# A change to a kernel

A Trainium2 kernel in raw Bass. Each change is traced through the code before it is run; then its result is given, and at the end why.

## The inputs

The reference program's inputs, by name, type and shape:

~~~text
x: float32 [4, 512, 256]
ctx_1024: float32 [4, 512, 256]
itok_BxS2_4_31999: int32 [4, 512]
ctxb_2048x64: float32 [4, 512, 64]
mask_1xS2_bf0: bool [1, 512]
L0_xattn_m_norm_w: float32 [256]
L0_xattn_in_proj_w: float32 [256, 1288]
L0_xattn_conv_w: float32 [768, 4]
L0_xattn_conv_b: float32 [768]
L0_xattn_dt_bias: float32 [8]
L0_xattn_A_log: float32 [8]
L0_xattn_D_skip: float32 [8]
L0_xattn_gnorm_w: float32 [512]
L0_xattn_out_proj_w: float32 [512, 256]
L0_xattn_ca_ln_w: float32 [256]
L0_xattn_ca_ln_b: float32 [256]
L0_xattn_Wq: float32 [256, 256]
L0_xattn_Wk: float32 [256, 256]
L0_xattn_Wv: float32 [256, 256]
L0_xattn_Wo: float32 [256, 256]
L1_xattn_W_q: float32 [256, 128]
L1_xattn_W_k: float32 [256, 128]
L1_xattn_W_v: float32 [256, 128]
L1_xattn_W_o: float32 [128, 256]
L1_xattn_w1: float32 [256, 256]
L1_xattn_b1: float32 [256]
L1_xattn_w2: float32 [256, 256]
L1_xattn_b2: float32 [256]
L2_xattn_q_norm_g: float32 [256]
L2_xattn_q_norm_b: float32 [256]
L2_xattn_kv_norm_g: float32 [256]
L2_xattn_kv_norm_b: float32 [256]
L2_xattn_Wq: float32 [256, 256]
L2_xattn_Wk: float32 [256, 256]
L2_xattn_Wv: float32 [256, 256]
L2_xattn_Wo: float32 [256, 256]
L2_xattn_bo: float32 [256]
L3_xattn_A: float32 [64, 64]
L3_xattn_Bmat: float32 [256, 64]
L3_xattn_Cmat: float32 [64, 256]
L3_xattn_W_in: float32 [256, 256]
L3_xattn_b_in: float32 [256]
L3_xattn_W_qkv: float32 [768, 256]
L3_xattn_b_qkv: float32 [768]
L3_xattn_W_o: float32 [256, 256]
L3_xattn_b_o: float32 [256]
L3_xattn_W_prog: float32 [256, 64]
L3_xattn_b_prog: float32 [256]
L3_xattn_g1: float32 [256]
L3_xattn_beta1: float32 [256]
L3_xattn_g2: float32 [256]
L3_xattn_beta2: float32 [256]
~~~

## The kernel

This version passes the check below. Parts that the changes do not touch are left out, as marked.

~~~python
from contextlib import ExitStack
import numpy as np
import concourse.bass as bass
from concourse import mybir
F32 = mybir.dt.float32
BF16 = mybir.dt.bfloat16
I32 = mybir.dt.int32
ALU = mybir.AluOpType
ACT = mybir.ActivationFunctionType
AX = mybir.AxisListType.X
P = 128
NB = 4
T = 512
D = 256
KD = D // P
NCH = T // P
NT = NB * NCH
EPS = 1e-5
DI = 512
NST = 128
HM = 8
HP = DI // HM
XBC = DI + 2 * NST
XG = XBC // P
CONV = 4
S3 = 64
class Layer:
    def __init__(self, name, heads, dh, kgroup, vcol):
        self.name, self.heads, self.dh = name, heads, dh
        self.width = heads * dh
        self.groups = self.width // P
        self.scale = float(dh) ** -0.5
        self.quads = heads // 4
        self.kgroup, self.vcol = kgroup, vcol
    def key_group(self, q):
        return q if self.dh == 32 else q // 2
    def head(self, q, g):
        return 4 * q + g if self.dh == 32 else 8 * (q // 2) + 2 * g + q % 2
L0 = Layer("L0", 8, 32, 0, 0)
L1 = Layer("L1", 8, 16, 2, 256)
L2 = Layer("L2", 16, 16, 3, 384)
L3 = Layer("L3", 8, 32, 5, 640)
LAYERS = (L0, L1, L2, L3)
KG = sum(l.groups for l in LAYERS)
VW = sum(l.width for l in LAYERS)
STAGES = [(c, li, b) for c in range(NCH) for li in range(4) for b in range(NB)]
NS = len(STAGES)
QUADS = [(G, q) for G, (c, li, b) in enumerate(STAGES) for q in range(LAYERS[li].quads)]
NQ = len(QUADS)
TURN = NQ // NCH
FIRST_QUAD = [min(i for i, (g, _) in enumerate(QUADS) if g == G) for G in range(NS)]
OCTETS = [(G, w) for G, (c, li, b) in enumerate(STAGES) for w in range(LAYERS[li].quads // 2)]
OCTET_AT = {gw: o for o, gw in enumerate(OCTETS)}
def last_quad(G):
    return FIRST_QUAD[G] + LAYERS[STAGES[G][1]].quads - 1
def turn_side(G):
    c, li, b = STAGES[G]
    return c * NB + b + 1
SCAN_FIRST = 15
SCAN_AT = {}
for _c in range(1, NCH):
    _ticks = range(4 * TURN * _c + SCAN_FIRST, 4 * TURN * (_c + 1))
    for _j in range(P):
        SCAN_AT[_ticks[_j * len(_ticks) // P]] = (_c - 1, _j)
def pack_plan():
    sizes = [
        ("ident", P), ("neghalf", 1), ("inv512", 1),
        ("wk0", KD * 256), ("wv0", KD * 256), ("wk1", KD * 128), ("wv1", KD * 128),
        ("wk2", KD * 256), ("wv2", KD * 256), ("wk3", KD * 256), ("wv3", KD * 256),
        ("wprog3", 256), ("bprog3", 256),
        ("kvg2", KD), ("kvb2", KD), ("g31", KD), ("b31", KD), ("bk3", KD), ("bv3", 256),
        ("tri_le", P), ("tri_gt", P), ("ones", P),
        ("inw", KD * 1288), ("mnorm", KD), ("gnorm", 4), ("convw", XG * CONV), ("convb", XG),
        ("dtb", HM), ("alog", HM), ("dskip", HM), ("outw", 4 * 256),
        ("wq0", KD * 256), ("wo0", KD * 256), ("lng0", KD), ("lnb0", KD),
        ("wq1", KD * 128), ("wo1", 256), ("w1", KD * 256), ("w2", KD * 256), ("b1", KD), ("b2", 256),
        ("wq2", KD * 256), ("wo2", 2 * 256), ("qg2", KD), ("qb2", KD), ("bo2", 256),
        ("wq3", KD * 256), ("wo3", KD * 256), ("bq3", KD), ("bo3", 256),
        ("win3", KD * 256), ("bin3", KD), ("bmat3", KD * S3), ("g32", KD), ("b32", KD),
        ("at3", S3), ("cmat3", 256),
        ("eyeb", NB), ("half16", 2),
    ]
    plan, at = {}, 0
    for name, n in sizes:
        plan[name] = (at, n)
        at += n
    return plan, at
PLAN, NPACK = pack_plan()
CUTS = [0, PLAN["tri_le"][0], PLAN["wq0"][0], NPACK]
def after_steps(li):
    step = dict(rd=0, rdT=1, on=2, wo=2, add=3)
    step.update({0: dict(tp=3), 1: dict(f_tp=3, f_xT=4, f_h=4, bias=5, f_relu=5, f_o=5, stats=6, nrm=7, tp=7),
                 2: dict(gelu=4, stats=5, nrm=6, tp=6), 3: dict(bias=2, stats=3, nrm=4, tp=4)}[li])
    tp = step["tp"]
    step.update(xT=tp + 1, q=tp + 1, qT=tp + 2, u_hT=tp + 2, u_u=tp + 2, u_out=tp + 3)
    return step
NEXT = 5
def next_steps(since, tp):
    return dict(stats=since, nrm=since + 1, tp=tp, xT=tp + 1, q=tp + 1, qT=tp + 2)
CHAINS_AT = {}
for _o, (_G, _w) in enumerate(OCTETS):
    CHAINS_AT.setdefault(2 * (FIRST_QUAD[_G] + 2 * _w + 2), []).append(_o)
BEFORE = 12
class Chain:
    def __init__(self, body):
        self.body = body
        self.step = next(body, None)
    def go_on(self, last):
        while self.step is not None and self.step <= last:
            self.step = next(self.body, None)
    def finish(self):
        self.go_on(1000)
def build(nc, x, ctx_in, probs, maskf, pack, kd, vd, out):
    with ExitStack() as stack:
        def sb(name, shape, dt=F32):
            return stack.enter_context(nc.sbuf_tensor(name, shape, dt))
        sems = {}
        def sem(name):
            if name not in sems:
                sems[name] = stack.enter_context(nc.semaphore(name))
            return sems[name]
        W = sb("W", [P, NPACK])
        def w(name, parts=None):
            a, n = PLAN[name]
            v = W[:, a:a + n]
            return v if parts is None else v.rearrange("p (k n) -> p k n", k=parts)
        def col(name, i):
            a, n = PLAN[name]
            return W[:, a + i:a + i + 1]
        def wide(ap, n):
            return ap.unsqueeze(2).to_broadcast([P, ap.shape[1], n])
        RES = sb("RES", [P, NT, D])
        res_by_b = RES[:, :, :].rearrange("p (c b) d -> p c b d", b=NB)
        CX = sb("CX", [P, NT, D])
        UTraw = sb("UT", [P, (T + 1) * NB])
        SSraw = sb("SS", [P, T * NB])
        R2 = sb("R2", [P, P + 1, NB])
        th3 = sb("th3", [S3, NB])
        UT = UTraw[0:S3, :].rearrange("p (t b) -> p t b", b=NB)
        SS = SSraw[0:S3 + NB, :].rearrange("p (t b) -> p t b", b=NB)
        m_rows = sb("m_rows", [P, T], BF16)
        ones_b = sb("ones_b", [P, P], BF16)
        at2 = sb("at2", [P, P])
        cm = sb("cm", [S3 + NB, D])
        pmT = sb("pmT", [S3, NB])
        negA = sb("negA", [P, HM])
# ... lines 147 to 154 left out
            def __init__(self, ap):
                self.ap, self.used = ap, 0
            def take(self, n):
                self.used += n
                assert self.used <= self.ap.shape[1]
                return self.ap[:, self.used - n:self.used]
        late = Carve(W[:, CUTS[2]:])
        KS = [late.take(KG * P).rearrange("p (g n) -> p g n", g=KG) for _ in range(2)]
        VS = [late.take(VW) for _ in range(2)]
# ... lines 164 to 172 left out
        NX = a1.take(NCH * D).rearrange("p (c d) -> p c d", c=NCH)
        NF = 4
# ... lines 175 to 180 left out
        XT = [(arena[:, 17920:18944] if b == 0 else CX[:, (b - 1) * NCH:b * NCH, :].rearrange("p a d -> p (a d)")
# ... lines 182 to 186 left out
            def __init__(self, at, seg, i):
                self.y, self.y2, self.xdt, self.zt, self.xr, self.xw, uT = (at.take(DI) for _ in range(7))
                self.uT = uT.rearrange("p (k n) -> p k n", k=4)
                self.seg = seg.rearrange("p (h n) -> p h n", h=HM)
                self.dec = sb(f"dec{i}", [P, 3, HM])
                self.BG = sb(f"BG{i}", [P, 2, P])
                self.st = sb(f"stm{i}", [P, 4])
        seg0 = a2.take(HM * P)
        seg1 = a2.take(HM * P)
        rooms = [Room(Carve(W[:, PLAN["wk0"][0]:PLAN["wprog3"][0]]), seg0, 0), Room(a2, seg1, 1)]
        dAm = sb("dAm", [P, HM, P])
        a3 = Carve(arena[:, :])
        kroom = Carve(W[:, PLAN["wk0"][0]:PLAN["kvg2"][0]])
        Ks = [kroom.take(KD * T).rearrange("p (g t) -> p g t", g=KD) for _ in range(4)]
        Vs = [a3.take(NCH * D).rearrange("p (k n) -> p k n", k=NCH) for _ in range(4)]
        PT = a3.take(8 * NCH * P).rearrange("p (u k n) -> p u k n", u=8, k=NCH)
        Pr = a3.take(4 * T).rearrange("p (u n) -> p u n", u=4)
        xrow = [a3.take(D) for _ in range(NB)]
        qT = [a3.take(4 * P).rearrange("p (q n) -> p q n", q=4) for _ in range(NB)]
        nrm = [a3.take(D) for _ in range(2)]
        xT = [a3.take(KD * P).rearrange("p (k n) -> p k n", k=KD) for _ in range(2)]
        hT = [a3.take(KD * P).rearrange("p (k n) -> p k n", k=KD) for _ in range(2)]
        orows = [a3.take(D) for _ in range(2)]
        oT = [a3.take(4 * P).rearrange("p (q n) -> p q n", q=4) for _ in range(2)]
        rdw = a3.take(2 * P)
        ov = [a3.take(2 * P) for _ in range(2)]
        ps = stack.enter_context(nc.psum_tensor("ps", [P, 8, 512], F32))
        bank = [[ps[:, 4 * s + i, :] for i in range(4)] for s in range(2)]
        psT = ps[:, 4, :]
        psX = [ps[:, 5, :], ps[:, 6, :]]
        psR = ps[:, 7, :]
        ident = w("ident")
        side = [[ps[:, 3 * s + i, :] for i in range(3)] for s in range(2)]
        item = [ps[:, 6, :], ps[:, 7, :]]
        def item_of(k, j):
            b, at = divmod(k, NCH)
            return None if at == 0 else (b, 2 * (at - 1) + j)
        def number(bg):
            return bg[0] * XG + bg[1]
        block = stack.enter_context(nc.Block())
        class Chains:
            def __init__(self, chain_of):
                self.chain_of = chain_of
                self.active = [(Chain(chain_of(None, b)), 5 * (b // 2) - BEFORE) for b in range(NB)]
            def at(self, h):
                for o in CHAINS_AT.get(h, ()):
                    self.active.append((Chain(self.chain_of(o, STAGES[OCTETS[o][0]][2])), h))
                for chain, since in self.active:
                    chain.go_on(h - since)
                self.active = [(chain, since) for chain, since in self.active if chain.step is not None]
        BEFORE_FIRST, AFTER_LAST = range(-BEFORE, 0), range(2 * NQ + 2, 2 * NQ + 14)
        @block.sync
        def _(sp):
            def load_ctx(b):
                sp.dma_start(CX[:, b * NCH:(b + 1) * NCH, :], ctx_in[b].rearrange("(k p) d -> p k d", p=P)
                             ).then_inc(sem(f"cin{b}"), 16)
            def load_x(b):
                sp.dma_start(res_by_b[:, :, b, :], x[b].rearrange("(k p) d -> p k d", p=P)).then_inc(sem(f"xin{b}"), 16)
            load_ctx(0)
            sp.dma_start(W[:, CUTS[0]:CUTS[1]], pack[:, CUTS[0]:CUTS[1]]).then_inc(sem("par0"), 16)
            load_x(0)
            sp.dma_start(W[:, CUTS[1]:CUTS[2]], pack[:, CUTS[1]:CUTS[2]]).then_inc(sem("par1"), 16)
            load_ctx(1)
            load_x(1)
            sp.dma_start(pb, probs.rearrange("b (k p) s -> p b k s", p=P)).then_inc(sem("pb_in"), 16)
            for b in range(2, NB):
                load_ctx(b)
                load_x(b)
            for k in range(NT):
                b, kt = divmod(k, NCH)
                sp.wait_ge(sem("c_dve"), k + 1)
                sp.dma_start(kd[b, :, :, kt * P:(kt + 1) * P], KS[k % 2]).then_inc(sem(f"c_st{k % 2}"), 16)
                sp.dma_start(vd[b, :, kt, :], VS[k % 2]).then_inc(sem(f"c_st{k % 2}"), 16)
                if k == 3:
                    sp.wait_ge(sem("mod_dve"), 6)
                    for i in range(3):
                        for g in range(4):
                            sp.dma_start(m_rows[32 * g + i:32 * g + i + 1, :], m_part[0:1, i, :]).then_inc(sem("mask_rows"), 16)
            for s in range(2):
                sp.wait_ge(sem(f"c_st{s}"), 32 * NT // 2)
            sp.dma_start(W[:, CUTS[2]:CUTS[3]], pack[:, CUTS[2]:CUTS[3]]).then_inc(sem("par_late"), 16)
            sp.wait_ge(sem("m_x1"), NT)
            for G, (c, li, b) in enumerate(STAGES):
                l = LAYERS[li]
                if G >= 4:
                    sp.wait_ge(sem("u_pv"), last_quad(G - 4) + 1)
                sp.dma_start(Ks[G % 4][:, 0:l.groups, :], kd[b, :, l.kgroup:l.kgroup + l.groups, :]
                             ).then_inc(sem(f"k_in{G % 4}"), 16)
                sp.dma_start(Vs[G % 4][:, :, 0:l.width], vd[b, :, :, l.vcol:l.vcol + l.width]
                             ).then_inc(sem(f"v_in{G % 4}"), 16)
            for i in range((NCH - 1) * NB):
                sp.wait_ge(sem("o_row"), i + 1)
                c, b = divmod(i, NB)
                sp.dma_start(out[b, c * P:(c + 1) * P, :], RES[:, i, :]).then_inc(sem("o_out"), 16)
            for b in range(NB):
                sp.wait_ge(sem("o_row"), (NCH - 1) * NB + b + 1)
                sp.dma_start(out[b, T - P:, :], RES[:, (NCH - 1) * NB + b, :]).then_inc(sem("o_out"), 16)
            sp.wait_ge(sem("o_out"), 16 * NT)
        @block.gpsimd
        def _(pool):
# ... lines 287 to 294 left out
            def root(dst, src, name, n):
                pool.wait_ge(sem(f"{name}_ve"), n)
                nc.gpsimd.tensor_tensor(dst, src, w("neghalf"), ALU.pow).then_inc(sem(f"{name}_rs"), 1)
            pool.wait_ge(sem("par0"), 16)
            def x_root(b):
                pool.wait_ge(sem("x_ve"), b + 1)
                nc.gpsimd.tensor_tensor(stx[:, 2, b, :], stx[:, 1, b, :], w("neghalf").to_broadcast([P, NCH]),
                                        ALU.pow).then_inc(sem("x_rs"), 1)
            def sum_probs():
                pool.wait_ge(sem("pb_in"), 16)
                nc.gpsimd.tensor_tensor(pbs, pb[:, :, 0, :], pb[:, :, 1, :], ALU.add).then_inc(sem("mod_pb"), 1)
                for i in range(2, NCH):
                    pool.wait_ge(sem("mod_pb"), i - 1)
                    nc.gpsimd.tensor_tensor(pbs, pbs, pb[:, :, i, :], ALU.add).then_inc(sem("mod_pb"), 1)
            def c_root(k):
                root(st[k % 2][:, 9:10], st[k % 2][:, 8:9], "c", k + 1)
            c_root(0)
            c_root(1)
            x_root(0)
            for k in range(NT):
                if k + 2 < NT:
                    c_root(k + 2)
                if k % NCH == NCH - 1 and k + 1 < NT:
                    x_root(k // NCH + 1)
                if k == 0:
                    sum_probs()
                if k == 4:
                    pool.wait_ge(sem("mod_mm"), 1)
                    pool.memset(Hst[:, :, :], 0.0).then_inc(sem("zeroed"), 1)
            for k in range(NT):
                root(rooms[k % 2].st[:, 2:3], rooms[k % 2].st[:, 1:2], "m2", k + 1)
            pool.wait_ge(sem("m_x1"), NT)
            pool.memset(UT[:, 0, :], 0.0).then_inc(sem("zeroed"), 1)
            def norm(kind, n, i):
                root(st[i][:, 9:10], st[i][:, 8:9], kind, n)
            def chain_of(o, b):
                if o is None:
                    yield next_steps(0, 1)["stats"]
                    norm("pre", b + 1, b % 2)
                    return
                G, wq = OCTETS[o]
                c, li, _ = STAGES[G]
                if LAYERS[li].quads != 2 * (wq + 1):
                    return
                n, step = turn_side(G), after_steps(li)
                if li:
                    yield step["stats"]
                    norm({1: "L2", 2: "L3", 3: "u"}[li], n, b % 2)
                if li == 3 and c + 1 < NCH:
                    yield next_steps(NEXT, 7)["stats"]
                    norm("pre", n + NB, b % 2)
            chains = Chains(chain_of)
            for h in range(-BEFORE, 2 * NQ + 14):
                chains.at(h)
        @block.scalar
        def _(act):
            act.wait_ge(sem("par0"), 16)
            def ctx_ev(k):
                X, s = side[k % 2], k % 2
                act.wait_ge(sem("c_tpn"), k + 1)
                if k >= 2:
                    act.wait_ge(sem("c_proj"), 4 * (k - 1))
                nc.scalar.copy(cT[s][0].rearrange("p k n -> p (k n)"), X[0][:, 0:D])
                for i, (g, bb) in ((1, ("kvg2", "kvb2")), (2, ("g31", "b31"))):
                    for kk in range(KD):
                        ins = nc.scalar.activation(cT[s][i][:, kk, :], X[0][:, D + kk * P:D + (kk + 1) * P], ACT.Identity,
                                                   bias=col(bb, kk), scale=col(g, kk))
                ins.then_inc(sem("c_ev"), 1)
            def ctx_keys(k):
                X, s = side[k % 2], k % 2
                act.wait_ge(sem("c_proj"), 4 * k + 2)
                if k >= 2:
                    act.wait_ge(sem(f"c_st{s}"), 32 * (k // 2))
                nc.scalar.copy(KS[s][:, 3:5, :], X[2][:, 0:D].rearrange("p (g n) -> p g n", g=2))
                for g in range(2):
                    nc.scalar.activation(KS[s][:, 5 + g, :], X[2][:, D + g * P:D + (g + 1) * P],
                                         ACT.Identity, bias=col("bk3", g))
            def ctx_values(k):
                act.wait_ge(sem("c_proj"), 4 * k + 3)
                nc.scalar.copy(VS[k % 2][:, 0:384], side[k % 2][0][:, 0:384]).then_inc(sem("c_act"), 1)
            def keep_xT(b):
                act.wait_ge(sem("xt_tp"), 2 * b + 1)
                if b == 0:
                    act.wait_ge(sem("par1"), 16)
                    act.wait_ge(sem("zeroed"), 2)
                nc.scalar.activation(XT[b][:, 0, :], item[0], ACT.Identity, scale=col("mnorm", 0)).then_inc(sem("xt_act"), 1)
            def keep_item(k, j):
                if item_of(k, j) is None:
                    return
                f = number(item_of(k, j))
                act.wait_ge(sem("m_in"), f + 1)
                if f >= NF:
                    act.wait_ge(sem("m_silu"), f - NF + 1)
                g = f % XG
                nc.scalar.copy(xpad[f % NF][:, CONV - 1:], item[j])
                nc.scalar.activation(acc[f % NF], item[j], ACT.Identity, bias=col("convb", g),
                                     scale=col("convw", g * CONV + CONV - 1)).then_inc(sem("m_fa"), 1)
            def silu(k, j):
                if item_of(k, j) is None:
                    return
                f = number(item_of(k, j))
                b, g = divmod(f, XG)
                act.wait_ge(sem("m_fc"), (f + 1) * (CONV - 1))
                if f == (NB - 1) * XG:
                    act.wait_ge(sem("mask_rows"), 16 * 12)
                nc.scalar.activation(xc[b][:, g, :], acc[f % NF], ACT.Silu).then_inc(sem("m_silu"), 1)
# ... lines 401 to 422 left out
            def masked_dA(k):
                for h in range(HM):
                    ins = nc.scalar.activation(dAm[:, h, :], w("tri_le"), ACT.Identity, scale=dts[:, 11, k, h:h + 1])
                ins.then_inc(sem("m_dAm"), 1)
# ... lines 427 to 477 left out
            def evac_xT(name, n, i, g=None, bias=None):
                act.wait_ge(sem(f"{name}_xtp"), n)
                src = psX[i]
                if g is None:
                    nc.scalar.copy(xT[i].rearrange("p k n -> p (k n)"), src[:, 0:D]).then_inc(sem(f"{name}_xT"), 1)
                else:
                    for kk in range(KD):
                        ins = nc.scalar.activation(xT[i][:, kk, :], src[:, kk * P:(kk + 1) * P], ACT.Identity,
                                                   bias=col(bias, kk), scale=col(g, kk))
                    ins.then_inc(sem(f"{name}_xT"), 1)
            def queries(l, n, b, step):
# ... lines 489 to 493 left out
                if l is L3:
                    for gi in range(2):
                        ins = nc.scalar.activation(qT[b][:, gi, :], psX[i][:, D + gi * P:D + (gi + 1) * P], ACT.Identity,
                                                   bias=bq3[:, gi:gi + 1], scale=l.scale)
                else:
                    src = psX[i][:, D:D + l.width]
                    if l is L0:
                        ins = nc.scalar.activation(qT[b][:, 0:l.quads, :].rearrange("p q n -> p (q n)"), src, ACT.Copy,
                                                   scale=l.scale)
                    else:
                        for e in range(2):
                            ins = nc.scalar.activation(qT[b][:, e:l.quads:2, :], src.rearrange("p (g n) -> p g n", g=l.groups),
# ... lines 506 to 541 left out
                act.wait_ge(sem("u_u"), n)
                nc.scalar.copy(UT[:, c * P + 1:(c + 1) * P + 1, b], psX[i][0:S3, 0:P]).then_inc(sem("u_out"), 1)
                if c + 1 < NCH:
                    yield from queries(L0, n + NB, b, next_steps(NEXT, 7))
            def tanh_step(c, j):
                n = c * P + j
                act.wait_ge(sem("r_z"), n + 1)
                if n:
                    act.wait_ge(sem("r_r"), n)
                nc.scalar.activation(th3[:, :], psR[0:S3, NB * j:NB * (j + 1)], ACT.Tanh,
                                     scale=0.5).then_inc(sem("r_th"), 1)
            def weights_of(Q, a):
                u = 4 * Q + a
                act.wait_ge(sem("u_mx"), 3 * Q + min(a, 2) + 1)
                if Q:
                    act.wait_ge(sem("u_tp"), u - 3)
                nc.scalar.activation(Pr[:, a, :], ps[:, a, :], ACT.Exp, bias=nmax[:, u % 32:u % 32 + 1],
                                     accum_out=den[:, u % 32:u % 32 + 1]).then_inc(sem("u_exp"), 1)
            def keep_turned(Q, a):
                act.wait_ge(sem("u_tp"), 4 * Q + a + 1)
                if Q >= 2:
                    act.wait_ge(sem("u_pv"), Q - 1)
                nc.scalar.copy(PT[:, (4 * Q + a) % 8, :, :].rearrange("p k n -> p (k n)"), psT
                               ).then_inc(sem("u_ev_act"), 1)
            def keep_values(Q):
                G, q = QUADS[Q]
                o = OCTET_AT[G, q // 2]
                l = LAYERS[STAGES[G][1]]
                if l.dh == 16 and q % 2:
                    return
                act.wait_ge(sem("u_pv"), Q + 1)
                if o >= 2:
                    act.wait_ge(sem("on"), o - 1)
                if l.dh == 16:
                    nc.scalar.activation(ov[o % 2][:, 0:P], psT[:, 0:P], ACT.Identity,
                                         scale=col("half16", 0)).then_inc(sem("u_cv"), 1)
                else:
                    nc.scalar.copy(ov[o % 2][:, q % 2 * P:(q % 2 + 1) * P], psT[:, 0:P]).then_inc(sem("u_cv"), 1)
            def scan(i):
                if i in SCAN_AT:
                    tanh_step(*SCAN_AT[i])
            chains = Chains(chain_of)
            for h in BEFORE_FIRST:
                chains.at(h)
            for Q in range(NQ + 1):
                if Q:
                    keep_turned(Q - 1, 2)
                scan(4 * Q - 1)
                if Q:
                    keep_turned(Q - 1, 3)
                scan(4 * Q)
                if Q < NQ:
                    weights_of(Q, 0)
                if Q:
                    keep_values(Q - 1)
                scan(4 * Q + 1)
                if Q < NQ:
                    weights_of(Q, 1)
                chains.at(2 * Q)
                chains.at(2 * Q + 1)
                if Q < NQ:
                    weights_of(Q, 2)
                scan(4 * Q + 2)
                if Q < NQ:
                    weights_of(Q, 3)
            scan(4 * NQ + 3)
            for h in AFTER_LAST:
                chains.at(h)
            act.wait_ge(sem("e_half"), 1)
            for j in range(P):
                act.wait_ge(sem("e_z"), j + 1)
                nc.scalar.activation(R2[0:S3, j + 1, :], psR[0:S3, NB * j:NB * (j + 1)], ACT.Silu).then_inc(sem("e_r"), 1)
        @block.vector
        def _(dve):
            def mask_parts():
                nc.vector.tensor_scalar(m_tmp[:, 0, :], m_row[:, :].bitcast(I32), -1e9, None, ALU.mult).then_inc(sem("mod_dve"), 1)
                dve.wait_ge(sem("mod_dve"), 1)
                nc.vector.tensor_copy(m_part[:, 0, :], m_tmp[:, 0, :]).then_inc(sem("mod_dve"), 1)
                dve.wait_ge(sem("mod_dve"), 2)
                nc.vector.tensor_tensor(m_tmp[:, 1, :], m_tmp[:, 0, :], m_part[:, 0, :], ALU.subtract).then_inc(sem("mod_dve"), 1)
                dve.wait_ge(sem("mod_dve"), 3)
                nc.vector.tensor_copy(m_part[:, 1, :], m_tmp[:, 1, :]).then_inc(sem("mod_dve"), 1)
                dve.wait_ge(sem("mod_dve"), 4)
                nc.vector.tensor_tensor(m_tmp[:, 2, :], m_tmp[:, 1, :], m_part[:, 1, :], ALU.subtract).then_inc(sem("mod_dve"), 1)
                dve.wait_ge(sem("mod_dve"), 5)
                nc.vector.tensor_copy(m_part[:, 2, :], m_tmp[:, 2, :]).then_inc(sem("mod_dve"), 1)
            def mod_rows():
                dve.wait_ge(sem("mod_mm"), 2)
                nc.vector.tensor_tensor(cm[S3:, :], item[0][S3:S3 + NB, 0:D], w("bprog3")[S3:S3 + NB, :],
                                        ALU.add).then_inc(sem("mod_dve"), 1)
            own = dict(stats=0, sums=0)
            def norm_stats(kind, n, i, src):
                own["stats"] += 2
                nc.vector.bn_stats(st[i][:, 0:6], src).then_inc(sem("norm_stats"), 1)
                dve.wait_ge(sem("norm_stats"), own["stats"] - 1)
                nc.vector.bn_aggr(st[i][:, 6:8], st[i][:, 0:6]).then_inc(sem("norm_stats"), 1)
                dve.wait_ge(sem("norm_stats"), own["stats"])
                nc.vector.tensor_scalar(st[i][:, 8:9], st[i][:, 7:8], EPS, None, ALU.add).then_inc(sem(f"{kind}_ve"), 1)
            def norm_rows(kind, n, i, src, dst):
                dve.wait_ge(sem(f"{kind}_rs"), n)
                nc.vector.tensor_scalar(dst, src, st[i][:, 6:7], st[i][:, 9:10], ALU.subtract,
                                        ALU.mult).then_inc(sem(f"{kind}_nrm"), 1)
            def ctx_norm(k):
                if k % NCH == 0:
                    dve.wait_ge(sem(f"cin{k // NCH}"), 16)
                norm_stats("c", k + 1, k % 2, CX[:, k, :])
                if k >= 2:
                    dve.wait_ge(sem("c_tpn"), k - 1)
                norm_rows("c", k + 1, k % 2, CX[:, k, :], cn[k % 2])
            def ctx_keys(k):
                X, s, kt = side[k % 2], k % 2, k % NCH
                dve.wait_ge(sem("c_proj"), 4 * k + 1)
                if k >= 2:
                    dve.wait_ge(sem(f"c_st{s}"), 32 * (k // 2))
                nc.vector.tensor_tensor(KS[s][:, 0:2, :], X[1][:, 0:256].rearrange("p (g n) -> p g n", g=2),
                                        keep[:, kt * P:(kt + 1) * P].unsqueeze(1).to_broadcast([P, 2, P]), ALU.mult)
                nc.vector.tensor_copy(KS[s][:, 2, :], X[1][:, 256:384]).then_inc(sem("c_keys"), 1)
            def ctx_values(k):
                X, s = side[k % 2], k % 2
                dve.wait_ge(sem("c_proj"), 4 * k + 4)
                nc.vector.tensor_copy(VS[s][:, 384:640], X[1][:, 0:256])
                dve.wait_ge(sem("c_act"), k + 1)
                nc.vector.tensor_tensor(VS[s][:, 640:896], X[1][:, 256:512], w("bv3"), ALU.add).then_inc(sem("c_dve"), 1)
# ... lines 665 to 677 left out
            def x_rows(b):
                dve.wait_ge(sem("x_rs"), b + 1)
                for c in range(NCH):
                    ins = nc.vector.tensor_scalar(NX[:, c, :], RES[:, c * NB + b, :], stx[:, 2, b, c:c + 1], None, ALU.mult)
                ins.then_inc(sem("x_nrm"), 1)
            def keep_xT(b):
                dve.wait_ge(sem("xt_tp"), 2 * b + 2)
                nc.vector.tensor_scalar(XT[b][:, 1, :], item[1], col("mnorm", 1), None, ALU.mult).then_inc(sem("xt_dve"), 1)
            def conv(k, j):
                if item_of(k, j) is None:
                    return
                f = number(item_of(k, j))
                g = f % XG
                dve.wait_ge(sem("m_fa"), f + 1)
                for i in range(CONV - 1):
                    if i:
                        dve.wait_ge(sem("m_fc"), f * (CONV - 1) + i)
                    nc.vector.scalar_tensor_tensor(acc[f % NF], xpad[f % NF][:, i:i + T], col("convw", g * CONV + i),
                                                   acc[f % NF], ALU.mult, ALU.add).then_inc(sem("m_fc"), 1)
            def out_weights():
                for k in range(4):
                    ins = nc.vector.tensor_scalar(w("outw", 4)[:, k, :], w("outw", 4)[:, k, :], col("gnorm", k), None, ALU.mult)
                ins.then_inc(sem("weights"), 1)
            def late_weights():
                dve.wait_ge(sem("par_late"), 16)
                nc.vector.tensor_scalar(at2[0:S3, 0:S3], W[0:S3, PLAN["at3"][0]:PLAN["at3"][0] + S3], 0.5, None, ALU.mult)
                nc.vector.tensor_scalar(bq3[:, :], w("bq3"), L3.scale, None, ALU.mult)
                nc.vector.tensor_scalar(half16q[:, :], w("half16"), L1.scale, None, ALU.mult)
                nc.vector.tensor_copy(cm[0:S3, :], W[0:S3, PLAN["cmat3"][0]:PLAN["cmat3"][0] + D]).then_inc(sem("weights"), 1)
            d = lambda k: dts[:, k, :, :]
            def time_steps(b):
                dve.wait_ge(sem("m_dt0"), b + 1)
                ins = nc.vector.tensor_tensor(dts[:, 0, b::NB, :], item[0][:, 0:NCH * HM].rearrange("p (c h) -> p c h", c=NCH),
                                              w("dtb").unsqueeze(1).to_broadcast([P, NCH, HM]), ALU.add)
                ins.then_inc(sem("m_dt"), 1)
            def softplus_front():
                dve.wait_ge(sem("m_dt"), NB)
                nc.vector.tensor_scalar(d(1), d(0), 0.0, None, ALU.max).then_inc(sem("m_soft"), 2)
                dve.wait_ge(sem("m_soft"), 2)
                nc.vector.scalar_tensor_tensor(d(2), d(1), -2.0, d(0), ALU.mult, ALU.add).then_inc(sem("m_soft"), 1)
# ... lines 718 to 752 left out
            for k in range(NT):
# ... lines 754 to 772 left out
                if at == NCH - 1 and b + 1 < NB:
                    x_square(NCH * (b + 1) + at)
                    ctx_values(k)
                    x_rows(b + 1)
                else:
                    ctx_values(k)
                    if b + 1 < NB:
# ... lines 780 to 832 left out
            def queries(kind, n, i, src, step, freed=None):
                yield step["stats"]
                norm_stats(kind, n, i, src)
                yield step["nrm"]
                if freed:
                    dve.wait_ge(sem(freed[0]), freed[1])
                norm_rows(kind, n, i, src, nrm[i])
            def add(dst, src, other, name, n):
                nc.vector.tensor_tensor(dst, src, other, ALU.add).then_inc(sem(name), 1)
                dve.wait_ge(sem(name), n)
            def add_more(dst, src, other):
                own["sums"] += 1
                add(dst, src, other, "row_sum", own["sums"])
            def chain_of(o, b):
                if o is None:
                    yield from queries("pre", b + 1, b % 2, RES[:, b, :], next_steps(0, 1), ("L0_xtp", b - 1) if b >= 2 else None)
                    return
                G, wq = OCTETS[o]
                c, li, _ = STAGES[G]
                l, i, n, step = LAYERS[li], b % 2, turn_side(G), after_steps(li)
                X, row, res = psX[i], xrow[b], RES[:, c * NB + b, :]
                u0 = 4 * (FIRST_QUAD[G] + 2 * wq)
                yield step["rd"]
                dve.wait_ge(sem("u_exp"), u0 + 8)
# ... lines 857 to 860 left out
                if l.dh == 16:
                    nc.vector.tensor_copy(rdw[:, 0:P].rearrange("p (g e n) -> p e g n", g=4, e=2),
                                          rden[:, :].rearrange("p (e g) -> p e g", e=2).unsqueeze(3).to_broadcast([P, 2, 4, 16])
                                          ).then_inc(sem("rdw"), 1)
                else:
                    nc.vector.tensor_copy(rdw.rearrange("p (h n) -> p h n", h=8), wide(rden[:, :], 32)).then_inc(sem("rdw"), 1)
                yield step["on"]
                dve.wait_ge(sem("u_cv"), u0 // 4 + 2)
                dve.wait_ge(sem("rdT"), o + 1)
                if l.dh == 16:
                    nc.vector.tensor_tensor(oT[i][:, wq, :], ov[o % 2][:, 0:P], X[:, D:D + P], ALU.mult).then_inc(sem("on"), 1)
                else:
                    nc.vector.tensor_tensor(oT[i][:, 0:2, :].rearrange("p a n -> p (a n)"), ov[o % 2], X[:, D:],
                                            ALU.mult).then_inc(sem("on"), 1)
# ... lines 875 to 897 left out
                if li == 3:
                    add_more(res, res, X[:, D:2 * D])
                    yield from queries("u", n, i, res, step, ("u_xtp", n - 2) if b >= 2 else None)
                    if c + 1 < NCH:
                        yield from queries("pre", n + NB, i, RES[:, (c + 1) * NB + b, :], next_steps(NEXT, 7), ("u_xtp", n))
            def silu_step(c, j):
                n = c * P + j
                dve.wait_ge(sem("r_th"), n + 1)
                nc.vector.scalar_tensor_tensor(R2[0:S3, j + 1, :], th3[:, :], 1.0, psR[0:S3, NB * j:NB * (j + 1)],
                                               ALU.add, ALU.mult).then_inc(sem("r_r"), 1)
                if j == P - 1:
                    dve.wait_ge(sem("r_r"), n + 1)
                    if c == 0:
                        dve.wait_ge(sem("picks"), 1)
                    nc.vector.scalar_tensor_tensor(SS[0:S3, c * P:(c + 1) * P, :], R2[0:S3, 1:, :], 0.5,
                                                   UT[:, c * P + 1:(c + 1) * P + 1, :], ALU.mult, ALU.add
                                                   ).then_inc(sem("r_ss"), 1)
                    dve.wait_ge(sem("r_ss"), c + 1)
                    nc.vector.tensor_copy(R2[0:S3, 0, :], R2[0:S3, P, :]).then_inc(sem("r_last"), 1)
            def maxima(Q, a):
                u = 4 * Q + 2 * a
                dve.wait_ge(sem("u_s"), Q + 1)
                if a == 0:
                    for g in range(2):
                        nc.vector.tensor_reduce(nmax[:, (u + g) % 32:(u + g) % 32 + 1], ps[:, g, :], AX, ALU.max,
                                                negate=True).then_inc(sem("u_mx"), 1)
                    return
                nc.vector.tensor_reduce(nmax[:, u % 32:u % 32 + 2], ps[:, 2:4, :], AX, ALU.max,
                                        negate=True).then_inc(sem("u_mx"), 1)
            def keep_odd_values(Q):
                G, q = QUADS[Q]
                o = OCTET_AT[G, q // 2]
                if LAYERS[STAGES[G][1]].dh == 32 or q % 2 == 0:
                    return
                dve.wait_ge(sem("u_pv"), Q + 1)
                dve.wait_ge(sem("u_cv"), Q)
                nc.vector.scalar_tensor_tensor(ov[o % 2][:, 0:P], psT[:, 0:P], col("half16", 1), ov[o % 2][:, 0:P], ALU.mult,
                                               ALU.add).then_inc(sem("u_cv"), 1)
            def keep_turned(Q, a):
                dve.wait_ge(sem("u_tp"), 4 * Q + a + 1)
                if Q >= 2:
                    dve.wait_ge(sem("u_pv"), Q - 1)
                nc.vector.tensor_copy(PT[:, (4 * Q + a) % 8, :, :].rearrange("p k n -> p (k n)"),
                                      ps[:, a, :]).then_inc(sem("u_ev_dve"), 1)
            def scan(i):
                if i in SCAN_AT:
                    silu_step(*SCAN_AT[i])
            chains = Chains(chain_of)
            for h in BEFORE_FIRST:
                chains.at(h)
            for Q in range(NQ + 1):
                chains.at(2 * Q)
                scan(4 * Q - 1)
                scan(4 * Q)
                if Q < NQ:
                    maxima(Q, 0)
                if Q:
                    keep_odd_values(Q - 1)
                scan(4 * Q + 1)
                if Q < NQ:
                    maxima(Q, 1)
                chains.at(2 * Q + 1)
                if Q < NQ:
                    keep_turned(Q, 0)
                scan(4 * Q + 2)
                if Q < NQ:
                    keep_turned(Q, 1)
            scan(4 * NQ + 3)
            for h in AFTER_LAST:
                chains.at(h)
            dve.wait_ge(sem("r_last"), NCH - 1)
            nc.vector.tensor_scalar(R2[0:S3, 0, :], R2[0:S3, 0, :], 0.5, None, ALU.mult).then_inc(sem("e_half"), 1)
            for i in range((NCH - 1) * NB):
                dve.wait_ge(sem("o_mm"), i + 1)
                nc.vector.tensor_tensor(RES[:, i, :], RES[:, i, :], ps[:, i % 4, 0:D], ALU.add).then_inc(sem("o_row"), 1)
            dve.wait_ge(sem("e_r"), P)
            nc.vector.tensor_tensor(SS[0:S3, T - P:, :], R2[0:S3, 1:, :], UT[:, T - P + 1:, :], ALU.add).then_inc(sem("e_half"), 1)
            for b in range(NB):
                dve.wait_ge(sem("o_mm"), (NCH - 1) * NB + b + 1)
                row = RES[:, (NCH - 1) * NB + b, :]
                nc.vector.tensor_tensor(row, row, ps[:, b, 0:D], ALU.add).then_inc(sem("o_row"), 1)
        @block.tensor
        def _(pe):
            mm = nc.tensor.matmul
            pe.wait_ge(sem("par0"), 16)
            def turn(dst, src, n):
                for k in range(n):
                    ins = nc.tensor.transpose(dst[:, k * P:(k + 1) * P], src[:, k * P:(k + 1) * P], ident)
                return ins
            def proj_T(dst, wname, src, n):
                for g in range(n):
                    for kk in range(KD):
                        ins = mm(dst[:, g * P:(g + 1) * P], w(wname, KD)[:, kk, g * P:(g + 1) * P], src[:, kk, :],
                                 start=kk == 0, stop=kk == KD - 1)
                return ins
            def proj(dst, wname, src, n, parts=KD, at_col=0):
                for kk in range(parts):
                    ins = mm(dst, src[:, kk, :], w(wname, parts)[:, kk, at_col:at_col + n], start=kk == 0, stop=kk == parts - 1)
                return ins
            inw = w("inw", KD)
            def ctx_turn(k):
                X = side[k % 2]
                if k >= 2:
                    pe.wait_ge(sem("c_act"), k - 1)
                if k % NCH == 0:
                    pe.wait_ge(sem(f"cin{k // NCH}"), 16)
                turn(X[0], CX[:, k, :], KD)
                pe.wait_ge(sem("c_nrm"), k + 1)
                turn(X[0][:, D:2 * D], cn[k % 2], KD).then_inc(sem("c_tpn"), 1)
            def ctx_keys(k):
                X, s = side[k % 2], k % 2
                pe.wait_ge(sem("c_ev"), k + 1)
                if k >= 2:
                    pe.wait_ge(sem("c_dve"), k - 1)
                proj_T(X[1][:, 0:256], "wk0", cT[s][0], 2)
                proj_T(X[1][:, 256:384], "wk1", cT[s][0], 1).then_inc(sem("c_proj"), 1)
                proj_T(X[2][:, 0:256], "wk2", cT[s][1], 2)
                proj_T(X[2][:, 256:512], "wk3", cT[s][2], 2).then_inc(sem("c_proj"), 1)
            def ctx_values(k):
                X, s = side[k % 2], k % 2
                proj(X[0][:, 0:256], "wv0", cT[s][0], 256)
                proj(X[0][:, 256:384], "wv1", cT[s][0], 128).then_inc(sem("c_proj"), 1)
                pe.wait_ge(sem("c_keys"), k + 1)
                proj(X[1][:, 0:256], "wv2", cT[s][1], 256)
                proj(X[1][:, 256:512], "wv3", cT[s][2], 256).then_inc(sem("c_proj"), 1)
            def items(k, j):
# ... lines 1024 to 1035 left out
                if at == 1:
# ... lines 1037 to 1039 left out
                    pe.wait_ge(sem("xt_dve"), b + 1)
                else:
                    pe.wait_ge(sem("m_fa"), f - 1)
                    if at == 2 and j == 0:
# ... lines 1044 to 1050 left out
            def time_steps(b):
                pe.wait_ge(sem("m_fa"), b * XG + 1)
                for c in range(NCH):
                    for kk in range(KD):
                        ins = mm(item[0][:, c * HM:(c + 1) * HM], XT[b][:, kk, c * P:(c + 1) * P], inw[:, kk, DI + XBC:],
                                 start=kk == 0, stop=kk == KD - 1)
                ins.then_inc(sem("m_dt0"), 1)
# ... lines 1058 to 1136 left out
            def queries(kind, l, n, b, step, freed=None):
# ... lines 1138 to 1141 left out
                if kind:
                    pe.wait_ge(sem(f"{kind}_nrm"), n)
                    turn(psX[i], nrm[i], KD).then_inc(sem(f"{l.name}_xtp"), 1)
                else:
                    pe.wait_ge(sem("x2"), n)
                    turn(psX[i], xrow[b], KD).then_inc(sem(f"{l.name}_xtp"), 1)
# ... lines 1148 to 1150 left out
            def chain_of(o, b):
                if o is None:
                    yield from queries("pre", L0, b + 1, b, next_steps(0, 1), ("L0_qT", b - 1) if b >= 2 else None)
                    return
                G, wq = OCTETS[o]
                c, li, _ = STAGES[G]
                l, i, n, step = LAYERS[li], b % 2, turn_side(G), after_steps(li)
                X = psX[i]
# ... lines 1159 to 1162 left out
                elif G < 2:
                    pe.wait_ge(sem("L0_qT"), NB)
                else:
                    p, pli, _ = STAGES[G - 2]
                    if pli < 3:
                        pe.wait_ge(sem(f"{LAYERS[pli + 1].name}_qT"), turn_side(G - 2))
                    elif p + 1 < NCH:
                        pe.wait_ge(sem("L0_qT"), turn_side(G - 2) + NB)
                    else:
                        pe.wait_ge(sem("u_out"), turn_side(G - 2))
                turn(X[:, D:], rdw, 1 if l.dh == 16 else 2).then_inc(sem("rdT"), 1)
                if l.quads != 2 * (wq + 1):
                    return
# ... lines 1176 to 1197 left out
                yield step["u_u"]
                pe.wait_ge(sem("u_hT"), n)
                for kk in range(KD):
                    ins = mm(X[0:S3, 0:P], w("bmat3", KD)[:, kk, :], hT[i][:, kk, :], start=kk == 0, stop=kk == KD - 1)
                ins.then_inc(sem("u_u"), 1)
                if c + 1 < NCH:
                    yield from queries("pre", L0, n + NB, b, next_steps(NEXT, 7), ("u_out", n))
            def preload(c):
                a3 = PLAN["at3"][0]
                pe.wait_ge(sem("zeroed"), 4)
                pe.wait_ge(sem("u_out"), NB * (c + 1))
                mm(psR, W[0:S3, a3:a3 + P], UT[:, c * P:(c + 1) * P, :].rearrange("p t b -> p (t b)"),
                   start=True, stop=True, skip_group_check=True)
            def state_step(c, j):
                n = c * P + j
                if j == 0:
                    if c:
                        pe.wait_ge(sem("r_last"), c)
                    preload(c)
                else:
                    pe.wait_ge(sem("r_r"), n)
                mm(psR[:, NB * j:NB * (j + 1)], at2[:, :], R2[:, j, :], start=False, stop=True,
                   skip_group_check=True).then_inc(sem("r_z"), 1)
            def scores(Q):
                G, q = QUADS[Q]
                c, li, b = STAGES[G]
                l = LAYERS[li]
                if q == 0:
                    pe.wait_ge(sem(f"k_in{G % 4}"), 16 * (G // 4 + 1))
                    pe.wait_ge(sem(f"{l.name}_qT"), turn_side(G))
                if Q:
                    pe.wait_ge(sem("u_exp"), 4 * Q)
                    pe.wait_ge(sem("u_ev_dve"), 2 * Q)
                for g in range(4):
                    rows = slice(32 * g, 32 * g + 32)
                    ins = mm(ps[:, g, :], qT[b][rows, q, :], Ks[G % 4][rows, l.key_group(q), :], start=True, stop=l is not L0)
                if l is L0:
                    for g in range(4):
                        rows = slice(32 * g, 32 * g + 3)
                        ins = mm(ps[:, g, :], ones_b[rows, :], m_rows[rows, :], start=False, stop=True)
                ins.then_inc(sem("u_s"), 1)
            def turn_weights(Q, a):
                pe.wait_ge(sem("u_exp"), 4 * Q + a + 1)
                if a == 2 and Q:
                    pe.wait_ge(sem("u_cv"), Q)
                if a == 3:
                    pe.wait_ge(sem("u_ev_act"), 2 * Q + 1)
                turn((ps[:, 0, :], ps[:, 1, :], psT, psT)[a], Pr[:, a, :], NCH).then_inc(sem("u_tp"), 1)
            def values(Q):
                G, q = QUADS[Q]
                c, li, b = STAGES[G]
                l = LAYERS[li]
                pe.wait_ge(sem("u_ev_act"), 2 * Q + 2)
                pe.wait_ge(sem("u_ev_dve"), 2 * Q + 2)
                if q == 0:
                    pe.wait_ge(sem(f"v_in{G % 4}"), 16 * (G // 4 + 1))
                for kt in range(NCH):
                    for g in range(4):
                        first = l.key_group(q) * P + 32 * g
                        ins = mm(psT[32 * g:32 * g + 32, 0:P], Vs[G % 4][:, kt, first:first + 32],
                                 PT[:, (4 * Q + g) % 8, kt, :], start=kt == 0, stop=kt == NCH - 1)
                ins.then_inc(sem("u_pv"), 1)
            def scan(i):
                if i in SCAN_AT:
                    state_step(*SCAN_AT[i])
            chains = Chains(chain_of)
            for h in BEFORE_FIRST:
                chains.at(h)
            for Q in range(NQ + 1):
                if Q:
                    turn_weights(Q - 1, 3)
                scan(4 * Q)
                if Q < NQ:
                    scores(Q)
                if Q:
                    values(Q - 1)
                scan(4 * Q + 1)
                chains.at(2 * Q)
                if Q < NQ:
                    turn_weights(Q, 0)
                scan(4 * Q + 2)
                if Q < NQ:
                    turn_weights(Q, 1)
                chains.at(2 * Q + 1)
                if Q < NQ:
                    turn_weights(Q, 2)
                scan(4 * Q + 3)
            for h in AFTER_LAST:
                chains.at(h)
            pe.wait_ge(sem("e_half"), 1)
            preload(NCH - 1)
            a3 = PLAN["at3"][0]
            for j in range(P):
                if j:
                    pe.wait_ge(sem("e_r"), j)
                mm(psR[0:S3, NB * j:NB * (j + 1)], W[0:S3, a3:a3 + S3], R2[0:S3, j, :], start=False, stop=True,
                   skip_group_check=True).then_inc(sem("e_z"), 1)
                i, odd = divmod(j, 10)
                if odd == 3 and i < (NCH - 1) * NB:
                    if i >= 4:
                        pe.wait_ge(sem("o_row"), i - 3)
                    c, b = divmod(i, NB)
                    mm(ps[:, i % 4, 0:D], SS[:, c * P:(c + 1) * P, b], cm[:, :], start=True, stop=True).then_inc(sem("o_mm"), 1)
            pe.wait_ge(sem("o_row"), (NCH - 1) * NB)
            pe.wait_ge(sem("e_half"), 2)
            for b in range(NB):
                mm(ps[:, b, 0:D], SS[:, T - P:, b], cm[:, :], start=True, stop=True).then_inc(sem("o_mm"), 1)
def kernel(**inputs):
    import concourse.bacc as bacc
    from concourse.bass_utils import run_bass_kernel_spmd
    def a(name):
        return np.asarray(inputs[name])
    def parts(m):
        k = m.shape[0] // P
        return m.reshape(k, P, -1).transpose(1, 0, 2).reshape(P, -1)
    def chan(v):
        return v.reshape(-1, P).T
    def rows(v):
        return np.broadcast_to(v.reshape(1, -1), (P, v.size))
    def half(m):
        out = np.zeros((P, m.shape[1]), np.float32)
        out[:m.shape[0]] = m
        return out
# ... lines 1321 to 1364 left out
    for name, arr in (("x", a("x")), ("ctx", a("ctx_1024")), ("probs", a("ctxb_2048x64")),
# ... lines 1366 to 1368 left out
        aps.append(nc.dram_tensor(f"in_{name}", arr.shape, mybir.dt.from_np(arr.dtype), kind="ExternalInput").ap())
    kd = nc.dram_tensor("keys", (NB, P, KG, T), F32, kind="Internal").ap()
    vd = nc.dram_tensor("values", (NB, P, NCH, VW), F32, kind="Internal").ap()
    out = nc.dram_tensor("out_0", (NB, T, D), F32, kind="ExternalOutput").ap()
# ... lines 1373 to 1376 left out
~~~

## The check

Each version is built for the chip and then run in the instruction-level simulator with its race detector on. The run must end, and the outputs must be finite and agree with the reference within bounds. A version can fail by a data race, a semaphore race, a deadlock, NaN or inf, wrong values, a read of memory that it has not written, or a refusal by the build. The simulator fills memory that was never written with NaN and refuses most reads of bytes that still belong to an earlier tile.

## Change 1, to the kernel above

~~~diff
--- before.py
+++ after.py
@@ -56,7 +56,7 @@
 def turn_side(G):
     c, li, b = STAGES[G]
     return c * NB + b + 1
-SCAN_FIRST = 15
+SCAN_FIRST = 19
 SCAN_AT = {}
 for _c in range(1, NCH):
     _ticks = range(4 * TURN * _c + SCAN_FIRST, 4 * TURN * (_c + 1))
@@ -99,7 +99,7 @@
     return dict(stats=since, nrm=since + 1, tp=tp, xT=tp + 1, q=tp + 1, qT=tp + 2)
 CHAINS_AT = {}
 for _o, (_G, _w) in enumerate(OCTETS):
-    CHAINS_AT.setdefault(2 * (FIRST_QUAD[_G] + 2 * _w + 2), []).append(_o)
+    CHAINS_AT.setdefault(2 * (FIRST_QUAD[_G] + 2 * _w + 3), []).append(_o)
 BEFORE = 12
 class Chain:
     def __init__(self, body):
@@ -234,7 +234,7 @@
                 for chain, since in self.active:
                     chain.go_on(h - since)
                 self.active = [(chain, since) for chain, since in self.active if chain.step is not None]
-        BEFORE_FIRST, AFTER_LAST = range(-BEFORE, 0), range(2 * NQ + 2, 2 * NQ + 14)
+        BEFORE_FIRST, AFTER_LAST = range(-BEFORE, 0), range(2 * NQ + 4, 2 * NQ + 16)
         @block.sync
         def _(sp):
             def load_ctx(b):
@@ -344,7 +344,7 @@
                     yield next_steps(NEXT, 7)["stats"]
                     norm("pre", n + NB, b % 2)
             chains = Chains(chain_of)
-            for h in range(-BEFORE, 2 * NQ + 14):
+            for h in range(-BEFORE, 2 * NQ + 16):
                 chains.at(h)
         @block.scalar
         def _(act):
@@ -583,21 +583,21 @@
             chains = Chains(chain_of)
             for h in BEFORE_FIRST:
                 chains.at(h)
-            for Q in range(NQ + 1):
-                if Q:
+            for Q in range(NQ + 2):
+                if 0 < Q <= NQ:
                     keep_turned(Q - 1, 2)
                 scan(4 * Q - 1)
-                if Q:
-                    keep_turned(Q - 1, 3)
+                chains.at(2 * Q)
+                if Q < NQ:
+                    weights_of(Q, 0)
+                if Q >= 2:
+                    keep_values(Q - 2)
                 scan(4 * Q)
                 if Q < NQ:
-                    weights_of(Q, 0)
-                if Q:
-                    keep_values(Q - 1)
+                    weights_of(Q, 1)
+                if 0 < Q <= NQ:
+                    keep_turned(Q - 1, 3)
                 scan(4 * Q + 1)
-                if Q < NQ:
-                    weights_of(Q, 1)
-                chains.at(2 * Q)
                 chains.at(2 * Q + 1)
                 if Q < NQ:
                     weights_of(Q, 2)
@@ -945,17 +945,17 @@
             chains = Chains(chain_of)
             for h in BEFORE_FIRST:
                 chains.at(h)
-            for Q in range(NQ + 1):
+            for Q in range(NQ + 2):
                 chains.at(2 * Q)
                 scan(4 * Q - 1)
+                if Q < NQ:
+                    maxima(Q, 0)
+                if Q >= 2:
+                    keep_odd_values(Q - 2)
                 scan(4 * Q)
                 if Q < NQ:
-                    maxima(Q, 0)
-                if Q:
-                    keep_odd_values(Q - 1)
+                    maxima(Q, 1)
                 scan(4 * Q + 1)
-                if Q < NQ:
-                    maxima(Q, 1)
                 chains.at(2 * Q + 1)
                 if Q < NQ:
                     keep_turned(Q, 0)
@@ -1239,15 +1239,17 @@
             def turn_weights(Q, a):
                 pe.wait_ge(sem("u_exp"), 4 * Q + a + 1)
                 if a == 2 and Q:
-                    pe.wait_ge(sem("u_cv"), Q)
+                    pe.wait_ge(sem("u_ev_act"), 2 * Q)
                 if a == 3:
                     pe.wait_ge(sem("u_ev_act"), 2 * Q + 1)
+                    if Q:
+                        pe.wait_ge(sem("u_cv"), Q)
                 turn((ps[:, 0, :], ps[:, 1, :], psT, psT)[a], Pr[:, a, :], NCH).then_inc(sem("u_tp"), 1)
             def values(Q):
                 G, q = QUADS[Q]
                 c, li, b = STAGES[G]
                 l = LAYERS[li]
-                pe.wait_ge(sem("u_ev_act"), 2 * Q + 2)
+                pe.wait_ge(sem("u_ev_act"), 2 * Q + (3 if Q + 1 < NQ else 2))
                 pe.wait_ge(sem("u_ev_dve"), 2 * Q + 2)
                 if q == 0:
                     pe.wait_ge(sem(f"v_in{G % 4}"), 16 * (G // 4 + 1))
@@ -1263,16 +1265,16 @@
             chains = Chains(chain_of)
             for h in BEFORE_FIRST:
                 chains.at(h)
-            for Q in range(NQ + 1):
-                if Q:
-                    turn_weights(Q - 1, 3)
-                scan(4 * Q)
+            for Q in range(NQ + 2):
                 if Q < NQ:
                     scores(Q)
-                if Q:
-                    values(Q - 1)
+                if Q >= 2:
+                    values(Q - 2)
+                scan(4 * Q)
+                chains.at(2 * Q)
+                if 0 < Q <= NQ:
+                    turn_weights(Q - 1, 3)
                 scan(4 * Q + 1)
-                chains.at(2 * Q)
                 if Q < NQ:
                     turn_weights(Q, 0)
                 scan(4 * Q + 2)
~~~

### Trace

1. Hunks in order.
 - `SCAN_FIRST` 15 to 19: ticks of the recurrence (psR bank 7, R2, th3; `r_z`, `r_th`, `r_r`).
 - `CHAINS_AT` key moves by +2 in h: every after-stage chain (psX banks 5 and 6, rdw, oT, xrow, qT) starts one quad later.
 - `AFTER_LAST` and the pool range grow by 2.
 - ACT loop: NQ+2 trips; `chains.at(2Q)` moves up, `keep_turned(.,3)` moves down, `keep_values` lags by two.
 - DVE loop: NQ+2 trips; `keep_odd_values` lags by two; two scans move.
 - PE waits: `turn_weights` a==2 waits `u_ev_act`, a==3 also waits `u_cv`; `values` waits `u_ev_act` 2Q+3.
 - PE loop: `scores(Q)` first, `values(Q-2)`, then `turn_weights(Q-1,3)` after `chains.at(2Q)`.
 chain_of, queries and some evacuation lines are partly left out.

2. Bank 4 (psT) order on PE. Around quad Q it is now: turn(Q+1,2) in trip Q+1, values(Q) in trip Q+2, turn(Q+1,3) in trip Q+2, turn(Q+2,2), values(Q+1). Does values(Q) overwrite turned weights not yet copied? It waits `u_ev_act >= 2*Q + 3`. ACT increments in the order keep_turned(Q,2)=2Q+1, (Q,3)=2Q+2, (Q+1,2)=2Q+3, so the count means exactly that turn(Q+1,2) was copied. Does turn(Q+1,3) overwrite values(Q)? It waits `u_cv >= Q+1`, and each quad adds one to `u_cv`, so keep_values(Q), or keep_odd_values(Q), is done. Does turn(Q+2,2) overwrite turn(Q+1,3)? It waits `u_ev_act >= 2(Q+2)`, which is keep_turned(Q+1,3). The Trainium skill's PSUM page makes two engines in one bank and quadrant an error even for reads, so both readers matter: keep_odd_values waits `u_cv >= Q` after ACT's half, and ACT's next psT read follows turn(Q+1,3), which waits for the DVE half. Bank 4 has a single owner throughout.

3. `u_cv` has two incrementing engines. Can an increment for quad Q overtake the one for Q-1? keep_values(Q) follows values(Q), which PE issues in trip Q+2 after turn(Q,3) in trip Q+1, and that turn waits `u_cv >= Q`. The increments stay ordered, so no wait has two ways to be met.

4. PT and Pr. PT has slots for two quads. keep_turned(Q,·) waits `u_pv >= Q-1`, which is values(Q-2). PE issues values(Q-2) in trip Q before turn(Q,0); DVE copies (Q,0) later in trip Q and ACT copies (Q,2) in trip Q+1. That is both safe and reachable. Pr[:,3] is read by turn(Q-1,3), now after scores(Q); weights_of(Q,3) waits `u_tp >= 4Q`, that very turn. The `u_tp` order (Q-1,3), (Q,0), (Q,1), (Q,2) is unchanged. Banks 0 to 3: scores(Q) still waits `u_exp >= 4Q` and `u_ev_dve >= 2Q`, so its earlier position needs nothing from turn(Q-1,3).

5. First trips, for a cycle. Q=0: turn(0,2) has no extra wait. Q=1: ACT does keep_turned(0,2), weights, keep_turned(0,3); PE turn(0,3) waits `u_ev_act` 1, and turn(1,2) waits 2. Q=2: ACT starts with keep_turned(1,2), count 3; PE values(0) waits 3; ACT weights_of(2,0) needs scores(2), already issued; keep_values(0) sets `u_cv` 1; turn(1,3) proceeds. No loop.

6. Last trips. Trip NQ: values(NQ-2) waits 2NQ-1, keep_turned(NQ-1,2), first in ACT's trip NQ; turn(NQ-1,3) and its copy also run there. Trip NQ+1: values(NQ-1) takes the `else 2` branch and waits 2NQ, which exists. keep_values and keep_odd_values for NQ-1 run in the same trip. Loop h ends at 2NQ+3 and `AFTER_LAST` starts at 2NQ+4: no gap or repeat. The last chain starts at 2(NQ-2+3)=2NQ+2 with final step 7, h=2NQ+9, below 2NQ+16.

7. Trip-internal cycle with chains and scans. ACT's `chains.at(2Q)` now precedes weights_of(Q,0). PE reaches its `chains.at(2Q)` after scores(Q), values(Q-2) and scan(4Q). values needs ACT's keep_turned(Q-1,2), which is ahead of ACT's chains. scan(4Q) needs `r_r` of the previous tick, at latest 4Q-1: ACT's tanh for it is ahead of ACT's chains, and DVE's silu follows DVE's `chains.at(2Q)`. Could DVE's step at h need PE at h? In the step table, DVE adds at 3 after PE `wo` at 2, `on` 2 after `rdT` 1, stats 6 after `f_o` 5; the dependence is on a smaller h. PE at h may need ACT or DVE at the same h (`f_xT`/`f_h` 4, `u_hT`/`u_u` 6, nrm/tp), and both come before it. All main chains move by an even 2, so parity is kept. PE's turn(Q-1,3) after the chains needs keep_values(Q-2) or, for odd quads with dh 16, keep_odd_values(Q-2); DVE places that before scan(4Q) and `maxima(Q,1)`, and it waits on nothing later. ACT's scan(4Q) needs PE scan(4Q), ahead of turn(Q-1,3); ACT's scan(4Q+1) follows keep_turned(Q-1,3), matching PE. DVE's scan(4Q+1) precedes keep_turned(Q,0), and PE's scan(4Q+2) precedes turn(Q,1). Nothing closes a ring.

8. Do later chains still meet deadlines? TURN is 40 (quads 2, 2, 4, 2, times four).
 - L1 with first quad q0: since 2q0+6, qT step 9, h=2q0+15, trip q0+7. L2 b=0 starts at q0+8. Met.
 - L2, b=3: second octet since 2q0+10, step 8, trip q0+9; L3 starts at q0+10. Met.
 - L3 to the next L0: step 9, trip q0+7, against q0+8. Met.
 - psX reuse in L1: stage G's rdT is at +9 of G-2's chain, and ACT's qT of G-2 is also +9, the same odd h. ACT reaches `chains.at(2Q+1)` after keep_turned(Q-1,3) and weights_of(Q,1), whose PE sources precede PE's `chains.at(2Q+1)`. Met.
 - `on` for quads q0, q0+1: h=2q0+10-2, trip q0+4; keep_values(q0+1) is in trip q0+3. Met.

9. Scan start. The last L3 stage before tick 160c has since 80c+2: `u_u` step 6 at h=80c+8, trip 40c+4, PE `chains.at(2Q)`; `u_out` at h=80c+9, ACT `chains.at(2Q+1)`. Tick 160c+19 is 4Q+3 of that trip, where PE's preload waits `u_out`. All that ACT needs up to there is already issued by PE. There are 160-19=141 ticks for 128 steps, so `_j*141//128` is distinct; the greatest index is 139, and the last tick is 4NQ-2. No step is dropped.

10. Rings of 32 in den and nmax (eight quads). The chain reads den at trip q0+3, and quad q0+8 rewrites it after `u_mx` from a later DVE instruction. Ordered. Ks/Vs reloads wait `u_pv` of stage G-4's last quad, one trip later than before, still several quads ahead of use. ov: keep_values waits `on >= o-1`, octet o-2's `on`, which is at trip q0 when needed at q0+2. Closed.

11. Weighing: no fault survives. The riskiest access is values(Q) writing bank 4 between turn(Q+1,2) and turn(Q+1,3); `u_ev_act` 2Q+3 and the moved `u_cv` wait close it. What remains is the left-out chain lines, whose relative timing the uniform shift preserves. The forecast is a pass.

Verdict before the run: it passes the check (chance of passing: 91 in 100).

### Result

The version passed the check.

## Why change 1 passed

A near version deadlocked:

~~~text
DeadlockException: Deadlock detected!
simulate(): machine quiescent with 35 timeline(s) still parked — deadlock:
  core 0 I-15941: parked on SemWait { wait: SyncWait { sync_type: semaphore, id: 213, ant_name: Some("u_out"), wait_mode: sem_ge_imm, wait_value: Some(4), wait_reg: None }, receive_overhead_ns: 29 }
  core 0 I-188: parked on SemWait { wait: SyncWait { sync_type: semaphore, id: 126, ant_name: Some("u_pv"), wait_mode: sem_ge_imm, wait_value: Some(44), wait_reg: None }, receive_overhead_ns: 0 }
[cut]
~~~

From that version to this one:

~~~diff
--- before.py
+++ after.py
@@ -57,5 +57,5 @@
     c, li, b = STAGES[G]
     return c * NB + b + 1
-SCAN_FIRST = 15
+SCAN_FIRST = 19
 SCAN_AT = {}
 for _c in range(1, NCH):
@@ -345,5 +345,5 @@
                     norm("pre", n + NB, b % 2)
             chains = Chains(chain_of)
-            for h in range(-BEFORE, 2 * NQ + 14):
+            for h in range(-BEFORE, 2 * NQ + 16):
                 chains.at(h)
         @block.scalar
~~~

The easiest place to break was the start of the recurrence. The diff delays every after-stage chain by one quad, and `preload(0)` needs all four `u_out` increments.

For the last L3 stage of the first chunk, the first quad is 38, so the new key is 2*(38+3)=82. `u_u` is step 6, h=88, which PE reaches at `chains.at(2 * Q)` in trip 44. ACT's `u_out` is step 7, h=89, trip 44.

With `SCAN_FIRST = 19` the first scan tick is 160+19=179=4*44+3, PE's last scan of trip 44, after both chain calls. PE has therefore issued everything that the wait depends on.

With 15 the tick is 175=4*43+3. PE would wait in trip 43 for `u_out` 4, which needs PE's own `u_u` matmuls of trip 44. The near run's message shows `u_out` waiting for 4, likely `pe.wait_ge(sem("u_out"), NB * (c + 1))`. The `u_pv` wait for 44 fits: `values(43)` lies beyond the stall.

The kernel before change 1 could use 15, because its key was 80: `u_u` came at h=86, trip 43, ahead of tick 175.

The rule comes from the code: an in-order stream must not wait on a result that its own later instruction feeds. The near version's pool range changes nothing here: pool's last chain step is h=2*NQ+5.

On a chip. No chip run of this version is shown, and a pass in the simulator leaves that open.

The trace in hindsight. The forecast was right. Step 9 decided it: it placed `u_u` at 80c+8, `u_out` at 80c+9 and tick 160c+19 in the same trip 40c+4, with PE's preload last. Recounted with c=1, these are 88, 89 and 179, and they hold; the 141 ticks, greatest index 139 and last tick 4NQ-2 hold as well.



Step 9 did not work out that a start of 15 would hang, which is what the near run adds. Steps 7, 8 and 10 rest partly on left-out chain lines; the pass settles their ordering doubts for the simulator only.

To carry over. When software-pipelined stages are delayed in a hand-ordered kernel, recompute the trip of every fixed start tick such as `SCAN_FIRST` whose wait depends on those stages, and check that the waiting engine issues its own contribution to that wait first.
